# A change to a kernel

A Trainium2 kernel in raw Bass. Each change is traced through the code before it is run; then its result is given, and at the end why.

## The inputs

From the reference program:

~~~python
kernel_name = 'mk_perceiver_d1_seqx_r8_1e815f'
~~~

The reference program's inputs, by name, type and shape:

~~~text
x: float32 [64, 32, 128]
ctx_1024: float32 [64, 257, 128]
mask_Bx1xSxS2_ik1: int32 [64, 1, 32, 257]
L0_xattn_w_out: float32 [128, 128]
L0_xattn_b_out: float32 [128]
L0_attn_Wq: float32 [128, 128]
L0_attn_bq: float32 [128]
L0_attn_Wk: float32 [128, 128]
L0_attn_bk: float32 [128]
L0_attn_Wv: float32 [128, 128]
L0_attn_bv: float32 [128]
L0_attn_Wo: float32 [128, 128]
L0_attn_norm_w: float32 [8]
L0_ffn_Wr: float32 [128, 8]
L0_ffn_W1: float32 [8, 128, 512]
L0_ffn_b1: float32 [8, 512]
L0_ffn_W2: float32 [8, 512, 128]
L0_ffn_b2: float32 [8, 128]
~~~

## The kernel

This version passes the check below. Parts that the changes do not touch are left out, as marked.

~~~python
import concourse.bass as bass
from concourse import mybir
from contextlib import ExitStack
import numpy as np
B, S, D = 64, 32, 128
SK = 257
H, DH = 16, 8
# ... lines 8 to 14 stand in the diff
ETF = 6
LN_EPS = 1e-5
RMS_EPS = float(np.finfo(np.float32).eps)
XSCALE = float(np.float32(1.0) / np.sqrt(np.float32(D)))
BIG = 1.0035028776097996e22
CONST_PARTS = [("ident", P), ("head16", H), ("head4", 4), ("hsame", 32), ("causal", S), ("cos", DH), ("sin", DH),
               ("before", P), ("ones", P), ("pick", GB * P), ("diag16", 16), ("tileno", ET), ("rev", E), ("fill", NT)]
# ... lines 22 to 26 left out
def const_table():
# ... lines 28 to 45 left out
    pick = np.zeros((P, GB, P))
# ... lines 47 to 57 left out
def perceiver_block(nc, x, ctx, mask, w_out_t, b_out, wqkv_t, bqkv, wo_t, norm_w, wr, w1, b1, w2, b2, consts, out, xs_dram, ys_dram):
# ... lines 59 to 61 left out
    AX = mybir.AxisListType
    ds = bass.ds
    stack = ExitStack()
    with stack:
        def sb(name, shape, dt=fp32):
            return stack.enter_context(nc.sbuf_tensor(name, shape, dt))
        def sem(name):
            return stack.enter_context(nc.semaphore(name))
        def after(eng, s, value):
            if isinstance(value, int) and value <= 0:
                return
            eng.wait_ge(s, value)
        C = sb("C", [P, CONST_N])
        def const(name, rows=P):
            lo, hi = CONST_AT[name]
            return C[0:rows, lo:hi]
        ident = const("ident")
        X = sb("X", [P, NT, D])
        XB = sb("XB", [P, NT, D])
        bout_bc = sb("bout_bc", [P, D])
        wout_sb = sb("wout_sb", [P, D])
# ... lines 83 to 89 stand in the diff
        pick_bf = sb("pick_bf", [P, GB, P], bf16)
        area = [sb(f"area{k}", [P, 4096]) for k in range(2)]
        KN, PN = GB * SK, 4 * (SK + 1)
        attn_area = sb("attn_area", [P, 2 * KN + 2 * PN])
        V = [area[1][:, 2048 + 1024 * u:3072 + 1024 * u].rearrange("p (k b d) -> p k b d", k=2, b=GB) for u in range(2)]
# ... lines 95 to 99 left out
        QB = [area[0][:, 2048 * u:2048 * (u + 1)].rearrange("p (b h q) -> p b h q", b=GB, h=H) for u in range(2)]
# ... lines 101 to 106 left out
        PLS = sb("PLS", [16, P])
        VLX = sb("VLX", [16, GB, P])
        PT = [[area[1][:, 1024 * k + 512 * v:1024 * k + 512 * v + 512] for v in range(2)] for k in range(2)]
        OSB = sb("OSB", [P, 512])
# ... lines 111 to 122 stand in the diff
        QS = [attn_area[:, GB * H * S * u:GB * H * S * (u + 1)].rearrange("p (b n) -> p b n", b=GB) for u in range(2)]
        PS = [sb(f"PS{u}", [P, H * S]) for u in range(2)]
        PM = [sb(f"PM{u}", [P, H * S]) for u in range(2)]
        OM2 = [sb(f"OM2{u}", [P, 4, P]) for u in range(2)]
# ... lines 127 to 148 left out
        R = stack.enter_context(nc.psum_tensor("R", [P, 4, 512], fp32))
        T, O, M = ([stack.enter_context(nc.psum_tensor(f"T{k}", [P, 512], fp32)) for k in range(2)],
                   stack.enter_context(nc.psum_tensor("O", [P, 512], fp32)),
                   stack.enter_context(nc.psum_tensor("M", [P, 512], fp32)))
        c_in = sem("c_in"); x_in = sem("x_in"); kl_in = sem("kl_in"); vl_in = sem("vl_in"); w_in = sem("w_in"); wb_in = sem("wb_in")
        moe_in = sem("moe_in")
        v_in = [[sem(f"v_in{h}{u}") for u in range(2)] for h in range(2)]
        mk_in = [sem(f"mk_in{u}") for u in range(2)]
        ln_st = sem("ln_st"); ln_a = sem("ln_a"); ln_b = sem("ln_b"); ln_c = sem("ln_c"); ln_var = sem("ln_var"); ln_eps = sem("ln_eps"); ln_pow = sem("ln_pow"); ln_rs = sem("ln_rs")
        mh_set = sem("mh_set"); xb_ready = sem("xb_ready"); pk_ready = sem("pk_ready")
        ktl_tr = sem("ktl_tr"); ktl_all = sem("ktl_all")
        rows_done = sem("rows_done"); max_done = sem("max_done"); exp_done = sem("exp_done")
        tr0 = sem("tr0"); tr1 = sem("tr1"); ev0 = sem("ev0"); ev1 = sem("ev1"); pv_done = sem("pv_done")
        mb_ready = sem("mb_ready"); xh_ready = sem("xh_ready"); ktl_ready = sem("ktl_ready")
        kt_tr = sem("kt_tr"); kt_ready = sem("kt_ready"); qt_tr = sem("qt_tr"); qt_ready = sem("qt_ready"); qb_ready = sem("qb_ready")
        plc = sem("plc"); plt = sem("plt"); pl_ready = sem("pl_ready"); vlx_ready = sem("vlx_ready"); left_done = sem("left_done")
        rz_done = sem("rz_done"); a_ready = sem("a_ready"); zm_done = sem("zm_done"); osb_ready = sem("osb_ready"); om_ready = sem("om_ready")
# ... lines 166 to 172 stand in the diff
        y2_done = sem("y2_done"); x2_done = sem("x2_done")
        xm_ready = sem("xm_ready"); xm_tr = sem("xm_tr"); xmt_ready = sem("xmt_ready"); lg_done = sem("lg_done"); lg_tiles = sem("lg_tiles")
        dve_step = sem("dve_step"); le_in = sem("le_in"); le_ready = sem("le_ready"); oh_ready = sem("oh_ready"); cnt_done = sem("cnt_done"); slot_ready = sem("slot_ready"); te_ready = sem("te_ready")
        scattered = sem("scattered"); xc_ready = sem("xc_ready"); xs_in0 = sem("xs_in0"); xs_in1 = sem("xs_in1")
        xs_tr = sem("xs_tr"); xst_ready = sem("xst_ready"); up_done = sem("up_done"); hb_ready = sem("hb_ready"); hg_ready = sem("hg_ready")
        ht_tr = sem("ht_tr"); ht_ready = sem("ht_ready"); down_done = sem("down_done"); ys_ready = sem("ys_ready"); ys_out = sem("ys_out")
        yg_in = [sem(f"yg_in{t}") for t in range(NT)]; res_ready = sem("res_ready"); out_sent = sem("out_sent")
        block = stack.enter_context(nc.Block())
        def tiles(eng, body, count=NT):
            body(0, 0)
            body(1, 1)
            with eng.Fori(1, count // 2) as i:
                body(2 * i, 0)
                body(2 * i + 1, 1)
            if count % 2:
                body(count - 1, 0)
        def attention_stages(eng, body):
# ... lines 190 to 198 left out
            body(NT, 0, cur=False)
            body(NT + 1, 1, cur=False, mid=False)
            body(NT + 2, 0, cur=False, mid=False)
        def expert_stages(eng, body):
            def stage(j, u):
                if isinstance(j, int):
                    body(j, u, j < ET, 1 <= j <= ET, 2 <= j <= ET + 1, j >= 3)
                else:
                    body(j, u, True, True, True, True)
            for j in range(ETF):
                stage(j, j % 2)
            with eng.Fori(ETF // 2, ET // 2) as i:
                stage(2 * i, 0)
                stage(2 * i + 1, 1)
# ... lines 213 to 225 stand in the diff
        def _(sp):
            sp.dma_start(C[:, :], consts).then_inc(c_in, 16)
            sp.dma_start(X[:, :, :], x.rearrange("(t b) q d -> (b q) t d", b=GB)).then_inc(x_in, 16)
            sp.dma_start(kl_rows[:, :], ctx[:, SK - 1, :]).then_inc(kl_in, 16)
            def rows_of(v, n):
                return v.rearrange("(a n) -> a n", a=1).broadcast_to([P, n])
            def group(G, u, cur, nxt, prev):
                if nxt:
                    w = 1 - u
                    after(sp, mb_ready, G)
                    sp.dma_start(MK[w][:, :], mask[ds(4 * (G + 1), GB), 0, :, :].rearrange("b q k -> (b q) k")).then_inc(mk_in[w], 16)
                    for half in range(2):
                        after(sp, pv_done, 4 * G - 2 + 2 * half)
                        src = ctx[ds(4 * (G + 1) + 2 * half, 2), :, :]
# ... lines 240 to 242 left out
                if isinstance(G, int) and G == -1:
                    sp.dma_start(bout_bc[:, :], b_out.rearrange("(a n) -> a n", a=1).broadcast_to([P, D])).then_inc(wb_in, 16)
                    sp.dma_start(wout_sb[:, :], w_out_t).then_inc(w_in, 16)
                    sp.dma_start(wqkv_sb[:, :], wqkv_t).then_inc(bw_in, 16)
                    sp.dma_start(wo_sb[:, :], wo_t).then_inc(bw_in, 16)
                    sp.dma_start(bqkv_bc[:, :], rows_of(bqkv, 3 * D)).then_inc(bw_in, 16)
                    sp.dma_start(nw_bc[:, :], rows_of(norm_w, DH)).then_inc(bw_in, 16)
                    sp.dma_start(wr_sb[:, :], wr).then_inc(bw_in, 16)
# ... lines 251 to 253 left out
                    sp.dma_start(xs_dram.rearrange("(j p) d -> p j d", p=P), zrow[:, :].rearrange("p (a d) -> p a d", a=1).broadcast_to([P, ET, D])).then_inc(xs_zero, 16)
                    for b in range(GB):
                        sp.dma_start(VLR[4 * b:4 * b + 4, :, :],
                                     ctx.rearrange("(t b) k d -> b k t d", b=GB)[b:b + 1, SK - 1, :, :].broadcast_to([4, NT, D])).then_inc(vl_in, 16)
# ... lines 258 to 272 left out
        @block.vector
        def _(dve):
            def ln_stats(r):
# ... lines 276 to 292 stand in the diff
            dve.wait_ge(c_in, 16)
            nc.vector.tensor_copy(pick_bf[:, :, :], const("pick").rearrange("p (b n) -> p b n", b=GB)).then_inc(pk_ready, 1)
            dve.wait_ge(ktl_tr, 1)
            nc.vector.tensor_copy(KTL[:, :], T[0][:, 0:B]).then_inc(ktl_all, 1)
            dve.wait_ge(ktl_all, 1)
            nc.vector.tensor_tensor(XB[:, :, :], X[:, :, :], bout_bc[:, :].rearrange("p (a d) -> p a d", a=1).broadcast_to([P, NT, D]), ALU.add).then_inc(xb_ready, 1)
# ... lines 299 to 304 stand in the diff
                        for pair in range(2):
# ... lines 306 to 316 stand in the diff
                        nc.vector.tensor_copy(PT[1][(s + 1) % 2][:, :], T[1][:, :]).then_inc(ev1, 1)
                    if s == 0 and nxt:
                        after(dve, rows_done, 16 * G)
                        dve.wait_ge(mk_in[w], 8 * (G + 3 - w))
                        nc.vector.tensor_scalar(MB[w][:, :], MK[w][:, :], 0.0, -BIG, ALU.is_equal, ALU.mult).then_inc(mb_ready, 1)
                        nc.vector.tensor_copy(KT[w][:, :, SK - 1], KTL[:, ds(4 * (G + 1), GB)]).then_inc(ktl_ready, 1)
# ... lines 323 to 328 stand in the diff
                        dve.wait_ge(plt, G)
# ... lines 330 to 335 stand in the diff
                    if s == 1 and nxt:
                        dve.wait_ge(qt_tr, G + 2)
                        after(dve, qb_ready, 4 * (G + 1))
                        nc.vector.tensor_copy(QT[:, :], M[:, P:2 * P]).then_inc(qt_ready, 1)
                    if s == 2 and prev:
                        dve.wait_ge(zm_done, G)
                        dve.wait_ge(osb_ready, G)
# ... lines 343 to 393 stand in the diff
                    dve.wait_ge(z_done, t - 2)
                    after(dve, y2_done, t - 4)
                    nc.vector.tensor_tensor(OM2[v][:, :, :].rearrange("p h (b q) -> p b h q", b=GB), R[:, :, 0:P].rearrange("p b (h q) -> p b h q", h=4),
                                            const("head4").rearrange("p (a h c) -> p a h c", a=1, c=1).broadcast_to([P, GB, 4, S]), ALU.mult).then_inc(om2_ready, 1)
                if cur:
                    dve.wait_ge(kq_ready, t + 1)
                    after(dve, s_done, t - 1)
                    for b in (2, 3):
                        nc.vector.tensor_tensor(QS[u][:, b, :].rearrange("p (h q) -> p h q", h=H),
                                                KQ[u][:, P + b * S:P + (b + 1) * S].rearrange("p (a q) -> p a q", a=1).broadcast_to([P, H, S]),
                                                const("head16").rearrange("p (h a) -> p h a", a=1).broadcast_to([P, H, S]), ALU.mult).then_inc(qsd_ready, 1)
                if mid:
                    dve.wait_ge(ps_ready, t)
                    after(dve, z_done, t - 2)
                    nc.vector.tensor_tensor(PM[v][:, :].rearrange("p (h q) -> p h q", q=S), PS[v][:, :].rearrange("p (h q) -> p h q", q=S),
                                            const("causal").rearrange("p (a q) -> p a q", a=1).broadcast_to([P, 16, S]), ALU.mult).then_inc(pm_ready, 1)
                if end:
                    dve.wait_ge(y2_done, t - 2)
                    nc.vector.tensor_tensor(X[:, one(t - 3), :], M[:, 0:D].rearrange("p (a d) -> p a d", a=1), XB[:, one(t - 3), :], ALU.add).then_inc(x2_done, 1)
                    dve.wait_ge(x2_done, t - 2)
                    nc.vector.bn_stats(stats[:, one(t - 3), :], X[:, one(t - 3), :]).then_inc(ln_st, 1)
# ... lines 415 to 424 stand in the diff
            def step(ins):
                count[0] += 1
                ins.then_inc(dve_step, 1)
                dve.wait_ge(dve_step, count[0])
            TT, TS, RED = nc.vector.tensor_tensor, nc.vector.tensor_scalar, nc.vector.tensor_reduce
            def per_e(v):
                return v[:, :].rearrange("p (t a) -> p t a", a=1).broadcast_to([P, NT, E])
            dve.wait_ge(lg_done, NT)
            step(nc.vector.tensor_copy(LG[:, :, :], O[:, 0:NT * E].rearrange("p (t e) -> p t e", e=E)))
            step(RED(r1[:, :], LG[:, :, :], AX.X, ALU.max))
            TT(LE[:, :, :], LG[:, :, :], per_e(r1), ALU.subtract).then_inc(le_in, 1)
            dve.wait_ge(le_ready, 1)
            step(RED(r2[:, :], LP[:, :, :], AX.X, ALU.add))
# ... lines 438 to 445 left out
            nc.vector.tensor_copy(SL[:, :, :], M[:, 0:NT * E].rearrange("p (t e) -> p t e", e=E)).then_inc(dve_step, 1)
# ... lines 447 to 477 left out
            def expert(j, u, cur, up, turn, down):
                v = 1 - u
                if up:
# ... lines 481 to 483 left out
                    nc.vector.tensor_tensor(HB[v][:, :].rearrange("p (a f) -> p a f", a=1), R[:, v:v + 1, :], B1[:, one(e), :], ALU.add).then_inc(hb_ready, 1)
                if down:
                    e = dve.value_load(te[0:1, one(j - 3)], min_val=0, max_val=E - 1)
                    dve.wait_ge(down_done, j - 2)
                    nc.vector.tensor_tensor(YS[:, one(j - 3), :], (O, M)[v][:, 0:D].rearrange("p (a d) -> p a d", a=1), B2[:, one(e), :], ALU.add).then_inc(ys_ready, 1)
            expert_stages(dve, expert)
            for t in range(NT):
                dve.wait_ge(yg_in[t], 16)
                nc.vector.scalar_tensor_tensor(YG[:, t, :], YG[:, t, :], pmax[:, t:t + 1], X[:, t, :], ALU.mult, ALU.add).then_inc(res_ready, 1)
        @block.scalar
        def _(act):
            def group(G, u, cur, nxt, prev):
                w = 1 - u
                for s in range(GB):
                    n = 4 * G + s
                    if s == 2 and prev:
                        act.wait_ge(left_done, G)
                        nc.scalar.activation(OSB[:, :], O[:, :], ACT.Copy).then_inc(osb_ready, 1)
                    if cur:
                        after(act, tr1, n - 1)
                        after(act, plc, n - 1)
                        for g in range(4):
                            act.wait_ge(max_done, 2 * n + g // 2 + 1)
                            nc.scalar.activation(PR[s % 2][:, g, 0:SK], R[:, g, 0:SK], ACT.Exp, bias=NM[s % 2][:, g:g + 1],
                                                 accum_out=ZS[u][:, 4 * s + g:4 * s + g + 1]).then_inc(exp_done, 1)
                    if (cur if s else prev):
                        act.wait_ge(tr0, n)
                        after(act, pv_done, n - 2)
                        nc.scalar.activation(PT[0][(s + 1) % 2][:, :], T[0][:, :], ACT.Copy).then_inc(ev0, 1)
                    if s == 0 and cur:
                        act.wait_ge(kt_tr, 2 * G + 2)
                        nc.scalar.activation(KT[u][:, 2:4, 0:2 * P], M[:, :].rearrange("p (b k) -> p b k", b=2), ACT.Copy).then_inc(kt_ready, 1)
                    if s == 3 and nxt:
# ... lines 517 to 532 stand in the diff
                    act.wait_ge(qk_tr, t + 1)
                    after(act, s_done, t - 1)
                    nc.scalar.activation(KQ[u][:, :], O[:, 0:2 * P], ACT.Copy).then_inc(kq_ready, 1)
                if mid:
                    after(act, z_done, t - 2)
                    nc.scalar.activation(VS[v][:, :].rearrange("p (a d) -> p a d", a=1), QKV[:, one(t - 1), 2 * D:3 * D], ACT.Copy).then_inc(vs_ready, 1)
                    act.wait_ge(s_done, t)
                    after(act, pm_ready, t - 2)
                    nc.scalar.activation(PS[v][:, :], T[v][:, :], ACT.Square, scale=1.0 / DH).then_inc(ps_ready, 1)
            attention_stages(act, attend)
            def router_in(t, u):
                act.wait_ge(xm_tr, t + 1)
                after(act, lg_done, t - 1)
                nc.scalar.activation(XNT[u][:, :], T[u][:, 0:P], ACT.Copy).then_inc(xmt_ready, 1)
# ... lines 547 to 549 left out
            def expert(j, u, cur, up, turn, down):
                v = 1 - u
                if cur:
                    act.wait_ge(xs_tr, j + 1)
                    after(act, up_done, j - 1)
                    nc.scalar.activation(XST[u][:, :], T[u][:, 0:P], ACT.Copy).then_inc(xst_ready, 1)
# ... lines 556 to 559 left out
                if turn:
                    act.wait_ge(ht_tr, j - 1)
                    after(act, down_done, j - 3)
                    nc.scalar.activation(HT[u][:, :, :], R[:, 2 + u, :].rearrange("p (c n) -> p c n", c=FC), ACT.Copy).then_inc(ht_ready, 1)
            expert_stages(act, expert)
        @block.gpsimd
        def _(pool):
            nc.gpsimd.memset(zrow[:, :], 0.0).then_inc(zr_set, 1)
# ... lines 568 to 574 stand in the diff
            pool.wait_ge(vl_in, 64)
            def group(G, u, cur, nxt, prev):
                w = 1 - u
                for s in range(GB):
                    n = 4 * G + s
                    if cur:
                        pool.wait_ge(exp_done, 4 * n + 4)
                        nc.gpsimd.tensor_tensor(PLG[u][:, 4 * s:4 * s + 4], PR[s % 2][:, :, SK - 1], const("ones")[:, 0:4], ALU.mult).then_inc(plc, 1)
                    if s == 0 and prev:
                        nc.gpsimd.tensor_tensor(VLX[:, :, :].rearrange("p b (g c) -> p b g c", g=4),
# ... lines 585 to 590 stand in the diff
                            after(pool, rows_done, 16 * G)
                        for b in (2 * s - 4, 2 * s - 3):
                            nc.gpsimd.tensor_tensor(QB[w][:, b, :, :],
# ... lines 594 to 622 stand in the diff
                    for b in (0, 1):
                        nc.gpsimd.tensor_tensor(QS[u][:, b, :].rearrange("p (h q) -> p h q", h=H),
# ... lines 625 to 632 stand in the diff
                nc.gpsimd.indirect_dma_start(xs_dram, bass.IndirectOffsetOnAxis(ap=slot[:, t:t + 1].bitcast(u32), axis=0), XB[:, t, :], None).then_inc(scattered, 16)
            pool.wait_ge(xs_in0, 16)
            def expert(j, u, cur, up, turn, down):
                if cur:
                    if isinstance(j, int) and j == ETF - 1:
                        pool.wait_ge(xs_in1, 16)
                    after(pool, xs_tr, j - 1)
                    nc.gpsimd.tensor_tensor(XC[u][:, :].rearrange("p (a d) -> p a d", a=1), XS[:, one(j), :],
                                            const("ones").rearrange("p (a d) -> p a d", a=1), ALU.mult).then_inc(xc_ready, 1)
# ... lines 642 to 646 left out
        def _(pe):
            pe.wait_ge(c_in, 16)
            pe.wait_ge(kl_in, 16)
            nc.tensor.transpose(T[0][:, 0:B], kl_rows[:, :], ident[0:B, 0:B]).then_inc(ktl_tr, 1)
# ... lines 651 to 653 left out
            def group(G, u, cur, nxt, prev):
                w = 1 - u
                for s in range(GB):
                    n = 4 * G + s
                    if cur:
# ... lines 659 to 661 left out
                        if s in (0, 2):
                            pe.wait_ge(kt_ready, 2 * G + 1 + s // 2)
                        pe.wait_ge(qb_ready, n + 1)
                        for g in range(4):
                            after(pe, exp_done, 4 * n - 3 + g)
                            nc.tensor.matmul(R[:, g, 0:SK], QB[u][:, s, 4 * g:4 * g + 4, :], KT[u][:, s, :], start=True, stop=False)
                            nc.tensor.matmul(R[:, g, 0:SK], pick_bf[:, s, :], MB[u][:, :], start=False, stop=True).then_inc(rows_done, 1)
# ... lines 669 to 688 left out
                    if s == 0 and cur:
                        pe.wait_ge(v_in[1][u], 16 * (G + 2 - u))
                        for b in range(2):
                            for kt in range(2):
                                last = nc.tensor.transpose(M[:, (2 * b + kt) * P:(2 * b + kt + 1) * P], V[u][:, kt, b + 2, :], ident)
                        last.then_inc(kt_tr, 1)
                    if s == 3 and nxt:
                        after(pe, x1_done, G)
                        if not prev:
                            pe.wait_ge(qt_ready, G + 2)
                        pe.wait_ge(v_in[0][w], 16 * (G + 3 - w))
                        for b in range(2):
                            for kt in range(2):
# ... lines 702 to 707 stand in the diff
                            pe.wait_ge(x1_done, G - 1)
# ... lines 709 to 714 stand in the diff
                    if s == 2 and prev:
# ... lines 716 to 721 stand in the diff
                    if (cur if s >= 2 else prev):
                        pe.wait_ge(ev0, n - 1)
                        pe.wait_ge(ev1, n - 1)
                        if s == 2 and prev:
# ... lines 726 to 728 left out
                        for kt in range(2):
                            for g in range(4):
                                last = nc.tensor.matmul(O[32 * g:32 * g + 32, b * P:(b + 1) * P], vv[:, kt, b, 32 * g:32 * g + 32],
# ... lines 732 to 756 stand in the diff
                if mid:
                    pe.wait_ge(kq_ready, t)
                    after(pe, ps_ready, t - 2)
                    pe.wait_ge(qsd_ready, 2 * t)
                    pe.wait_ge(qsp_ready, 2 * t)
                    for b in range(GB):
                        last = nc.tensor.matmul(T[v][32 * b:32 * b + 32, :], KQ[v][:, 32 * b:32 * b + 32], QS[v][:, b, :], start=True, stop=True)
                    last.then_inc(s_done, 1)
                zs = (isinstance(t, int) and 2 <= t <= NT + 1) or not isinstance(t, int)
# ... lines 766 to 771 left out
                if end:
                    for h in range(4):
                        last = nc.tensor.matmul(M[:, 0:D], OM2[v][:, h, :], wo_sb[:, :], start=(h == 0), stop=(h == 3))
                    last.then_inc(y2_done, 1)
                if zs:
                    for b in range(GB):
                        for g in range(4):
                            last = nc.tensor.matmul(R[32 * g:32 * g + 32, b, 0:P], VS[u][32 * b:32 * b + 32, 32 * g:32 * g + 32],
# ... lines 780 to 782 left out
            def logits(t, u):
                pe.wait_ge(xmt_ready, t + 1)
                nc.tensor.matmul(O[:, ds(E * t, E)], XNT[u][:, :], wr_sb[:, :], start=True, stop=True).then_inc(lg_done, 1)
# ... lines 786 to 792 stand in the diff
            logits(NT - 1, 1)
            pe.wait_ge(oh_ready, 1)
            onehot = OH[:, :, :].rearrange("p t e -> p (t e)")
            nc.tensor.matmul(M[:, 0:NT * E], const("before"), onehot, start=True, stop=True)
            nc.tensor.matmul(T[0][:, 0:NT * E], const("ones"), onehot, start=True, stop=True).then_inc(cnt_done, 1)
            pe.wait_ge(wexp_in, 96)
            pe.wait_ge(te_ready, 1)
            def expert(j, u, cur, up, turn, down):
                v = 1 - u
                if cur:
                    pe.wait_ge(xc_ready, j + 1)
                    after(pe, xst_ready, j - 1)
                    nc.tensor.transpose(T[u][:, 0:P], XC[u][:, :], ident).then_inc(xs_tr, 1)
                if up:
# ... lines 807 to 809 left out
                    nc.tensor.matmul(R[:, v, :], XST[v][:, :], W1S[:, one(e), :], start=True, stop=True).then_inc(up_done, 1)
# ... lines 811 to 852 left out
~~~

## The check

Each version is built for the chip and then run in the instruction-level simulator with its race detector on. The run must end, and the outputs must be finite and agree with the reference within bounds. A version can fail by a data race, a semaphore race, a deadlock, NaN or inf, wrong values, a read of memory that it has not written, or a refusal by the build. The simulator fills memory that was never written with NaN and refuses most reads of bytes that still belong to an earlier tile.

## Change 1, to the kernel above

~~~diff
--- before.py
+++ after.py
@@ -8,7 +8,6 @@
 P = 128
 GB = P // S
 NT = B // GB
-TC = 4
 E, F = 8, 512
 FC = F // P
 ET = (B * S) // P + E - 1
@@ -83,7 +82,7 @@
         stats = sb("stats", [P, NT, 6])
         s1 = sb("s1", [P, NT]); s2 = sb("s2", [P, NT]); s3 = sb("s3", [P, NT]); s4 = sb("s4", [P, NT]); s5 = sb("s5", [P, NT])
         mean = sb("mean", [P, NT]); var = sb("var", [P, NT]); rstd = sb("rstd", [P, NT])
-        mhalf = sb("mhalf", [P, NT])
+        mhalf = sb("mhalf", [P, 2 * H])
         kl_rows = sb("kl_rows", [B, D])
         KTL = sb("KTL", [P, B])
         VLR = sb("VLR", [16, NT, D])
@@ -111,12 +110,11 @@
         OM = sb("OM", [P, 4, P])
         wqkv_sb = sb("wqkv_sb", [P, 3 * D]); bqkv_bc = sb("bqkv_bc", [P, 3 * D]); wo_sb = sb("wo_sb", [P, D]); nw_bc = sb("nw_bc", [P, DH])
         cosw = sb("cosw", [P, DH]); sinw = sb("sinw", [P, DH])
-        XN = [sb(f"XN{u}", [P, D]) for u in range(2)]
+        XN = sb("XN", [P, D]); XM = [sb(f"XM{u}", [P, D]) for u in range(2)]
         XNT = [sb(f"XNT{u}", [P, P]) for u in range(2)]
         QKV = sb("QKV", [P, NT, 3 * D])
-        SQ = area[0][:, :].rearrange("p (t n) -> p t n", t=NT)
-        QKC = area[1][:, :].rearrange("p (t n) -> p t n", t=NT)
-        MS = sb("MS", [P, NT * 2 * H]); RN = sb("RN", [P, NT * 2 * H]); RT = sb("RT", [P, NT * 2 * H])
+        SQ = sb("SQ", [P, 2 * D]); QKC = sb("QKC", [P, 2 * D]); SN = sb("SN", [P, 2 * D])
+        MQ = sb("MQ", [P, 2 * H]); MS = sb("MS", [P, 2 * H]); RN = sb("RN", [P, 2 * H])
         QKR = [sb(f"QKR{u}", [P, 2 * D]) for u in range(2)]
         VS = [sb(f"VS{u}", [P, D]) for u in range(2)]
         KQ = [sb(f"KQ{u}", [P, 2 * P]) for u in range(2)]
@@ -166,7 +164,7 @@
         y_done = sem("y_done"); x1_done = sem("x1_done")
         bw_in = sem("bw_in"); wexp_in = sem("wexp_in"); zr_set = sem("zr_set"); xs_zero = sem("xs_zero"); cw_ready = sem("cw_ready")
         xn_ready = sem("xn_ready"); xn_tr = sem("xn_tr"); xnt_ready = sem("xnt_ready"); qkv_done = sem("qkv_done"); qkv_ready = sem("qkv_ready"); xr_ready = sem("xr_ready")
-        sq_ready = sem("sq_ready"); ms_sum = sem("ms_sum"); ms_ready = sem("ms_ready"); rt_ready = sem("rt_ready"); rn_step = sem("rn_step"); qkn_ready = sem("qkn_ready")
+        sq_ready = sem("sq_ready"); ms_sum = sem("ms_sum"); ms_ready = sem("ms_ready"); rn_ready = sem("rn_ready"); rot_ready = sem("rot_ready"); qkn_ready = sem("qkn_ready")
         sin_ready = sem("sin_ready"); cos_ready = sem("cos_ready")
         qkr_ready = sem("qkr_ready"); vs_ready = sem("vs_ready"); qk_tr = sem("qk_tr"); kq_ready = sem("kq_ready"); qsd_ready = sem("qsd_ready"); qsp_ready = sem("qsp_ready")
         s_done = sem("s_done"); ps_ready = sem("ps_ready"); pm_ready = sem("pm_ready"); z_done = sem("z_done"); om2_ready = sem("om2_ready")
@@ -213,13 +211,17 @@
             for j in range(ET // 2 * 2, ET + 3):
                 stage(j, j % 2)
         def groups(eng, body):
-            body(-1, 1, False, True, False)
-            body(0, 0, True, True, False)
-            with eng.Fori(0, (NT - 2) // 2) as i:
-                body(2 * i + 1, 1, True, True, True)
-                body(2 * i + 2, 0, True, True, True)
-            body(NT - 1, 1, True, False, True)
-            body(NT, 0, False, False, True)
+            def stage(G):
+                body(G, G % 2, 0 <= G < NT, -1 <= G < NT - 1, 1 <= G <= NT)
+            for G in range(-1, 5):
+                stage(G)
+            with eng.Fori(0, (NT - 6) // 2) as i:
+                body(2 * i + 5, 1, True, True, True)
+                body(2 * i + 6, 0, True, True, True)
+            for G in range(NT - 1, NT + 4):
+                stage(G)
+        def behind(G, lag):
+            return not isinstance(G, int) or 0 <= G - lag < NT
         def one(expr):
             return ds(expr, 1)
         @block.sync
@@ -276,17 +278,19 @@
                 if r == 0:
                     for t in range(NT):
                         nc.vector.bn_stats(stats[:, t, :], X[:, t, :]).then_inc(ln_st, 1)
-                dve.wait_ge(ln_st, NT * (r + 1))
-                me, ve, mo, vo = (stats[:, :, k] for k in (1, 2, 4, 5))
-                nc.vector.tensor_tensor(s1[:, :], me, mo, ALU.add).then_inc(ln_a, 1)
-                nc.vector.tensor_tensor(s2[:, :], me, mo, ALU.subtract).then_inc(ln_a, 1)
-                nc.vector.tensor_tensor(s3[:, :], ve, vo, ALU.add).then_inc(ln_a, 1)
-                dve.wait_ge(ln_a, 3 * (r + 1))
-                nc.vector.tensor_scalar(mean[:, :], s1[:, :], 0.5, None, ALU.mult).then_inc(ln_b, 1)
-                nc.vector.tensor_tensor(s4[:, :], s2[:, :], s2[:, :], ALU.mult).then_inc(ln_b, 1)
-                nc.vector.tensor_scalar(s5[:, :], s3[:, :], 1.0 / D, LN_EPS, ALU.mult, ALU.add).then_inc(ln_b, 1)
-                dve.wait_ge(ln_b, 3 * (r + 1))
-                nc.vector.scalar_tensor_tensor(var[:, :], s4[:, :], 0.25, s5[:, :], ALU.mult, ALU.add).then_inc(ln_var, 1)
+                ln_moments(ds(0, NT), NT * (r + 1), 0 if r == 0 else NT + 1)
+            def ln_moments(t, seen, before):
+                dve.wait_ge(ln_st, seen)
+                me, ve, mo, vo = (stats[:, t, k] for k in (1, 2, 4, 5))
+                nc.vector.tensor_tensor(s1[:, t], me, mo, ALU.add).then_inc(ln_a, 1)
+                nc.vector.tensor_tensor(s2[:, t], me, mo, ALU.subtract).then_inc(ln_a, 1)
+                nc.vector.tensor_tensor(s3[:, t], ve, vo, ALU.add).then_inc(ln_a, 1)
+                dve.wait_ge(ln_a, 3 * before + 3)
+                nc.vector.tensor_scalar(mean[:, t], s1[:, t], 0.5, None, ALU.mult).then_inc(ln_b, 1)
+                nc.vector.tensor_tensor(s4[:, t], s2[:, t], s2[:, t], ALU.mult).then_inc(ln_b, 1)
+                nc.vector.tensor_scalar(s5[:, t], s3[:, t], 1.0 / D, LN_EPS, ALU.mult, ALU.add).then_inc(ln_b, 1)
+                dve.wait_ge(ln_b, 3 * before + 3)
+                nc.vector.scalar_tensor_tensor(var[:, t], s4[:, t], 0.25, s5[:, t], ALU.mult, ALU.add).then_inc(ln_var, 1)
             dve.wait_ge(x_in, 16)
             ln_stats(0)
             dve.wait_ge(wb_in, 16)
@@ -299,6 +303,11 @@
             dve.wait_ge(ln_rs, 1)
             def group(G, u, cur, nxt, prev):
                 w = 1 - u
+                if isinstance(G, int) and G == 2:
+                    dve.wait_ge(bw_in, 80)
+                    nc.vector.tensor_tensor(cosw[:, :], const("cos"), nw_bc[:, :], ALU.mult).then_inc(cw_ready, 1)
+                    nc.vector.tensor_tensor(sinw[:, :], const("sin"), nw_bc[:, :], ALU.mult).then_inc(cw_ready, 1)
+                    dve.wait_ge(cw_ready, 2)
                 for s in range(GB):
                     n = 4 * G + s
                     if cur:
@@ -306,11 +315,15 @@
                             dve.wait_ge(rows_done, 4 * n + 2 * pair + 2)
                             nc.vector.tensor_reduce(NM[s % 2][:, 2 * pair:2 * pair + 2], R[:, 2 * pair:2 * pair + 2, 0:SK],
                                                     AX.X, ALU.max, negate=True).then_inc(max_done, 1)
+                    if s == 1 and behind(G, 3):
+                        dve.wait_ge(qkv_done, G - 2)
+                        nc.vector.tensor_tensor(QKV[:, one(G - 3), :], M[:, 0:3 * D].rearrange("p (a n) -> p a n", a=1), bqkv_bc[:, :].rearrange("p (a n) -> p a n", a=1), ALU.add).then_inc(qkv_ready, 1)
                     if s == 3 and prev:
                         dve.wait_ge(y_done, G)
                         nc.vector.tensor_tensor(X[:, one(G - 1), :], M[:, 0:D].rearrange("p (a d) -> p a d", a=1), XB[:, one(G - 1), :], ALU.add).then_inc(x1_done, 1)
                         dve.wait_ge(x1_done, G)
                         nc.vector.bn_stats(stats[:, one(G - 1), :], X[:, one(G - 1), :]).then_inc(ln_st, 1)
+                        ln_moments(one(G - 1), NT + G, G)
                     if (cur if s else prev):
                         dve.wait_ge(tr1, n)
                         after(dve, pv_done, n - 2)
@@ -323,6 +336,32 @@
                         after(dve, qt_tr, G + 1)
                         nc.vector.tensor_scalar(XH[:, :], X[:, one(G + 1), :], mean[:, one(G + 1)], rstd[:, one(G + 1)],
                                                 ALU.subtract, ALU.mult).then_inc(xh_ready, 1)
+                    if s == 0 and behind(G, 2):
+                        dve.wait_ge(ln_rs, G)
+                        nc.vector.tensor_scalar(XN[:, :], X[:, one(G - 2), :], mean[:, one(G - 2)], rstd[:, one(G - 2)], ALU.subtract, ALU.mult).then_inc(xn_ready, 1)
+                        dve.wait_ge(xn_ready, G - 1)
+                        nc.vector.tensor_tensor(XB[:, one(G - 2), :], X[:, one(G - 2), :], XN[:, :].rearrange("p (a d) -> p a d", a=1), ALU.add).then_inc(xr_ready, 1)
+                    if s == 0 and behind(G, 4):
+                        dve.wait_ge(rn_ready, G - 3)
+                        after(dve, sin_ready, G - 4)
+                        qk = QKV[:, one(G - 4), 0:2 * D].rearrange("p a (n d) -> p (a n) d", d=DH)
+                        qkc = QKC[:, :].rearrange("p (n d) -> p n d", d=DH)
+                        nc.vector.tensor_tensor(qkc, qk, RN[:, :].rearrange("p (n a) -> p n a", a=1).broadcast_to([P, 2 * H, DH]), ALU.mult).then_inc(qkn_ready, 1)
+                        dve.wait_ge(qkn_ready, G - 3)
+                        nc.vector.tensor_tensor(qk, qkc, cosw[:, :].rearrange("p (a d) -> p a d", a=1).broadcast_to([P, 2 * H, DH]), ALU.mult).then_inc(cos_ready, 1)
+                    if s == 2 and behind(G, 4):
+                        dve.wait_ge(sin_ready, G - 3)
+                        dve.wait_ge(cos_ready, G - 3)
+                        qk = QKV[:, one(G - 4), 0:2 * D].rearrange("p a (n two) -> p a n two", two=2)
+                        sn = SN[:, :].rearrange("p (a n two) -> p a n two", a=1, two=2)
+                        for odd in range(2):
+                            nc.vector.tensor_tensor(qk[:, :, :, odd], qk[:, :, :, odd], sn[:, :, :, 1 - odd], ALU.add).then_inc(rot_ready, 1)
+                    if s == 2 and behind(G, 3):
+                        dve.wait_ge(sq_ready, G - 2)
+                        nc.vector.tensor_reduce(MQ[:, :], SQ[:, :].rearrange("p (n d) -> p n d", d=DH), AX.X, ALU.add).then_inc(ms_sum, 1)
+                        dve.wait_ge(ms_sum, G - 2)
+                        after(dve, rn_ready, G - 3)
+                        nc.vector.tensor_scalar(MS[:, :], MQ[:, :], 1.0 / DH, RMS_EPS, ALU.mult, ALU.add).then_inc(ms_ready, 1)
                     if s == 1 and prev:
                         dve.wait_ge(exp_done, 16 * G)
                         nc.vector.reciprocal(RZ[:, :], ZS[w][:, :]).then_inc(rz_done, 1)
@@ -330,6 +369,11 @@
                         if nxt:
                             dve.wait_ge(qt_tr, G + 2)
                         nc.vector.tensor_copy(PLS[:, :], M[0:16, 0:P]).then_inc(pl_ready, 1)
+                    if s == 1 and behind(G, 2):
+                        dve.wait_ge(xn_tr, G - 1)
+                        after(dve, qkv_done, G - 2)
+                        nc.vector.tensor_copy(XNT[0][:, :], M[:, 2 * P:3 * P]).then_inc(xnt_ready, 1)
+                    if s == 1 and prev:
                         dve.wait_ge(rz_done, G)
                         nc.vector.tensor_tensor(A[:, :, :], RZ[:, :].rearrange("p (n a) -> p n a", a=1).broadcast_to([P, 16, 32]),
                                                 const("hsame").rearrange("p (a n) -> p a n", a=1).broadcast_to([P, 16, 32]), ALU.mult).then_inc(a_ready, 1)
@@ -343,51 +387,6 @@
                         nc.vector.tensor_tensor(OM[:, :, :].rearrange("p h (b q) -> p b h q", b=GB), OSB[:, :].rearrange("p (b h q) -> p b h q", b=GB, h=4),
                                                 M[:, :].rearrange("p (b h q) -> p b h q", b=GB, h=4), ALU.mult).then_inc(om_ready, 1)
             groups(dve, group)
-            dve.wait_ge(x1_done, NT)
-            ln_stats(1)
-            dve.wait_ge(ln_rs, 2)
-            dve.wait_ge(bw_in, 80)
-            nc.vector.tensor_tensor(cosw[:, :], const("cos"), nw_bc[:, :], ALU.mult).then_inc(cw_ready, 1)
-            nc.vector.tensor_tensor(sinw[:, :], const("sin"), nw_bc[:, :], ALU.mult).then_inc(cw_ready, 1)
-            def project_in(t, u):
-                after(dve, xn_tr, t - 1)
-                nc.vector.tensor_scalar(XN[u][:, :], X[:, one(t), :], mean[:, one(t)], rstd[:, one(t)], ALU.subtract, ALU.mult).then_inc(xn_ready, 1)
-                dve.wait_ge(xn_ready, t + 1)
-                nc.vector.tensor_tensor(XB[:, one(t), :], X[:, one(t), :], XN[u][:, :].rearrange("p (a d) -> p a d", a=1), ALU.add).then_inc(xr_ready, 1)
-                if not (isinstance(t, int) and t < 2):
-                    projected(t - 2, u)
-            def projected(t, u):
-                dve.wait_ge(qkv_done, t + 1)
-                nc.vector.tensor_tensor(QKV[:, one(t), :], R[:, u:u + 1, 0:3 * D], bqkv_bc[:, :].rearrange("p (a n) -> p a n", a=1), ALU.add).then_inc(qkv_ready, 1)
-            tiles(dve, project_in)
-            projected(NT - 2, 0)
-            projected(NT - 1, 1)
-            hd = "p (n d) -> p n d"
-            for c in range(NT // TC):
-                dve.wait_ge(sq_ready, c + 1)
-                nc.vector.tensor_reduce(RN[:, TC * 2 * H * c:TC * 2 * H * (c + 1)], SQ[:, TC * c:TC * (c + 1), :].rearrange("p t n -> p (t n)").rearrange(hd, d=DH), AX.X, ALU.add).then_inc(ms_sum, 1)
-            dve.wait_ge(ms_sum, NT // TC)
-            nc.vector.tensor_scalar(MS[:, :], RN[:, :], 1.0 / DH, RMS_EPS, ALU.mult, ALU.add).then_inc(ms_ready, 1)
-            dve.wait_ge(rt_ready, 1)
-            nc.vector.reciprocal(RN[:, :], RT[:, :]).then_inc(rn_step, 1)
-            dve.wait_ge(rn_step, 1)
-            nc.vector.tensor_tensor(RT[:, :], RN[:, :], RN[:, :], ALU.mult).then_inc(rn_step, 1)
-            dve.wait_ge(rn_step, 2)
-            nc.vector.tensor_tensor(RT[:, :], RT[:, :], MS[:, :], ALU.mult).then_inc(rn_step, 1)
-            dve.wait_ge(rn_step, 3)
-            nc.vector.tensor_scalar(RT[:, :], RT[:, :], -0.5, 1.5, ALU.mult, ALU.add).then_inc(rn_step, 1)
-            dve.wait_ge(rn_step, 4)
-            nc.vector.tensor_tensor(RN[:, :], RN[:, :], RT[:, :], ALU.mult).then_inc(rn_step, 1)
-            dve.wait_ge(rn_step, 5)
-            for c in range(NT // TC):
-                nc.vector.tensor_tensor(QKC[:, TC * c:TC * (c + 1), :].rearrange("p t (n d) -> p t n d", d=DH),
-                                        QKV[:, TC * c:TC * (c + 1), 0:2 * D].rearrange("p t (n d) -> p t n d", d=DH),
-                                        RN[:, 2 * H * TC * c:2 * H * TC * (c + 1)].rearrange("p (t n a) -> p t n a", t=TC, a=1).broadcast_to([P, TC, 2 * H, DH]),
-                                        ALU.mult).then_inc(qkn_ready, 1)
-                dve.wait_ge(qkn_ready, c + 1)
-                nc.vector.tensor_tensor(QKV[:, TC * c:TC * (c + 1), 0:2 * D].rearrange("p t (n d) -> p t n d", d=DH),
-                                        QKC[:, TC * c:TC * (c + 1), :].rearrange("p t (n d) -> p t n d", d=DH),
-                                        cosw[:, :].rearrange("p (a b d) -> p a b d", a=1, b=1).broadcast_to([P, TC, 2 * H, DH]), ALU.mult).then_inc(cos_ready, 1)
             def attend(t, u, first=False, cur=True, mid=True, end=True):
                 v = 1 - u
                 if end:
@@ -415,10 +414,10 @@
             attention_stages(dve, attend)
             dve.wait_ge(x2_done, NT)
             ln_stats(2)
-            dve.wait_ge(ln_rs, 3)
+            dve.wait_ge(ln_rs, NT + 2)
             def routed_in(t, u):
                 after(dve, xm_tr, t - 1)
-                nc.vector.tensor_scalar(XN[u][:, :], X[:, one(t), :], mean[:, one(t)], rstd[:, one(t)], ALU.subtract, ALU.mult).then_inc(xm_ready, 1)
+                nc.vector.tensor_scalar(XM[u][:, :], X[:, one(t), :], mean[:, one(t)], rstd[:, one(t)], ALU.subtract, ALU.mult).then_inc(xm_ready, 1)
                 nc.vector.tensor_scalar(XB[:, one(t), :], X[:, one(t), :], mean[:, one(t)], rstd[:, one(t)], ALU.subtract, ALU.mult).then_inc(xm_ready, 1)
             tiles(dve, routed_in)
             count = [0]
@@ -517,16 +516,6 @@
                         act.wait_ge(kt_tr, 2 * G + 3)
                         nc.scalar.activation(KT[w][:, 0:2, 0:2 * P], M[:, :].rearrange("p (b k) -> p b k", b=2), ACT.Copy).then_inc(kt_ready, 1)
             groups(act, group)
-            def transposed(t, u):
-                act.wait_ge(xn_tr, t + 1)
-                after(act, qkv_done, t - 1)
-                nc.scalar.activation(XNT[u][:, :], T[u][:, 0:P], ACT.Copy).then_inc(xnt_ready, 1)
-            tiles(act, transposed)
-            for c in range(NT // TC):
-                act.wait_ge(qkv_ready, TC * (c + 1))
-                nc.scalar.activation(SQ[:, TC * c:TC * (c + 1), :], QKV[:, TC * c:TC * (c + 1), 0:2 * D], ACT.Square).then_inc(sq_ready, 1)
-            act.wait_ge(ms_ready, 1)
-            nc.scalar.activation(RT[:, :], MS[:, :], ACT.Sqrt).then_inc(rt_ready, 1)
             def attend(t, u, first=False, cur=True, mid=True, end=True):
                 v = 1 - u
                 if cur:
@@ -568,7 +557,7 @@
             nc.gpsimd.memset(mhalf[:, :], -0.5).then_inc(mh_set, 1)
             pool.wait_ge(mh_set, 1)
             pool.wait_ge(ln_var, 1)
-            nc.gpsimd.tensor_tensor(s4[:, :], var[:, :], mhalf[:, :], ALU.pow).then_inc(ln_pow, 1)
+            nc.gpsimd.tensor_tensor(s4[:, :], var[:, :], mhalf[:, 0:NT], ALU.pow).then_inc(ln_pow, 1)
             pool.wait_ge(ln_pow, 1)
             nc.gpsimd.tensor_scalar(rstd[:, :], s4[:, :], XSCALE, None, ALU.mult).then_inc(ln_rs, 1)
             pool.wait_ge(c_in, 16)
@@ -585,6 +574,15 @@
                                                 VLR[:, one(G - 1), :].rearrange("p a (g c) -> p a g c", g=4).broadcast_to([16, GB, 4, 32]),
                                                 const("diag16", 16).rearrange("p (b g a) -> p b g a", b=GB, a=1).broadcast_to([16, GB, 4, 32]),
                                                 ALU.mult).then_inc(vlx_ready, 1)
+                    if s == 0 and behind(G, 4):
+                        pool.wait_ge(qkn_ready, G - 3)
+                        after(pool, rot_ready, 2 * (G - 4))
+                        nc.gpsimd.tensor_tensor(SN[:, :].rearrange("p (n d) -> p n d", d=DH), QKC[:, :].rearrange("p (n d) -> p n d", d=DH),
+                                                sinw[:, :].rearrange("p (a d) -> p a d", a=1).broadcast_to([P, 2 * H, DH]), ALU.mult).then_inc(sin_ready, 1)
+                    if s == 1 and behind(G, 3):
+                        pool.wait_ge(qkv_ready, G - 2)
+                        after(pool, ms_sum, G - 3)
+                        nc.gpsimd.tensor_tensor(SQ[:, :].rearrange("p (a n) -> p a n", a=1), QKV[:, one(G - 3), 0:2 * D], QKV[:, one(G - 3), 0:2 * D], ALU.mult).then_inc(sq_ready, 1)
                     if s >= 2 and nxt:
                         if s == 2:
                             pool.wait_ge(qt_ready, G + 2)
@@ -594,29 +592,24 @@
                                                     QT[:, b * S:(b + 1) * S].rearrange("p (a q) -> p a q", a=1).broadcast_to([P, H, S]),
                                                     const("head16").rearrange("p (h a) -> p h a", a=1).broadcast_to([P, H, S]),
                                                     ALU.mult).then_inc(qb_ready, 1)
+                if prev:
+                    pool.wait_ge(ln_var, G + 1)
+                    nc.gpsimd.tensor_tensor(rstd[:, one(G - 1)], var[:, one(G - 1)], mhalf[:, 0:1], ALU.pow).then_inc(ln_rs, 1)
+                if behind(G, 3):
+                    pool.wait_ge(ms_ready, G - 2)
+                    after(pool, qkn_ready, G - 3)
+                    nc.gpsimd.tensor_tensor(RN[:, :], MS[:, :], mhalf[:, :], ALU.pow).then_inc(rn_ready, 1)
             groups(pool, group)
-            pool.wait_ge(ln_var, 2)
-            nc.gpsimd.tensor_tensor(rstd[:, :], var[:, :], mhalf[:, :], ALU.pow).then_inc(ln_rs, 1)
-            pool.wait_ge(cw_ready, 2)
-            flat = "p t (n d) -> p (t n) d"
-            for c in range(NT // TC):
-                pool.wait_ge(qkn_ready, c + 1)
-                nc.gpsimd.tensor_tensor(SQ[:, TC * c:TC * (c + 1), :].rearrange(flat, d=DH), QKC[:, TC * c:TC * (c + 1), :].rearrange(flat, d=DH),
-                                        sinw[:, :].rearrange("p (a d) -> p a d", a=1).broadcast_to([P, TC * 2 * H, DH]), ALU.mult).then_inc(sin_ready, 1)
-            pool.wait_ge(sin_ready, NT // TC)
-            pool.wait_ge(cos_ready, NT // TC)
-            def rotate(t, u):
+            pool.wait_ge(rot_ready, 2 * NT)
+            def rotated(t, u):
                 after(pool, qk_tr, t - 1)
-                r = QKR[u][:, :].rearrange("p (a n two) -> p a n two", a=1, two=2)
-                c = QKV[:, one(t), 0:2 * D].rearrange("p a (n two) -> p a n two", two=2)
-                sn = SQ[:, one(t), :].rearrange("p a (n two) -> p a n two", two=2)
-                for odd in range(2):
-                    nc.gpsimd.tensor_tensor(r[:, :, :, odd], c[:, :, :, odd], sn[:, :, :, 1 - odd], ALU.add).then_inc(qkr_ready, 1)
+                nc.gpsimd.tensor_tensor(QKR[u][:, :].rearrange("p (a n) -> p a n", a=1), QKV[:, one(t), 0:2 * D],
+                                        const("pick")[:, 0:2 * D].rearrange("p (a n) -> p a n", a=1), ALU.bypass).then_inc(qkr_ready, 1)
             def attend(t, u, first=False, cur=True, mid=True, end=True):
                 if first:
-                    rotate(0, 0)
+                    rotated(0, 0)
                 if cur and not (isinstance(t, int) and t == NT - 1):
-                    rotate(t + 1, 1 - u)
+                    rotated(t + 1, 1 - u)
                 if cur:
                     pool.wait_ge(kq_ready, t + 1)
                     after(pool, s_done, t - 1)
@@ -625,8 +618,8 @@
                                                 KQ[u][:, P + b * S:P + (b + 1) * S].rearrange("p (a q) -> p a q", a=1).broadcast_to([P, H, S]),
                                                 const("head16").rearrange("p (h a) -> p h a", a=1).broadcast_to([P, H, S]), ALU.mult).then_inc(qsp_ready, 1)
             attention_stages(pool, attend)
-            pool.wait_ge(ln_var, 3)
-            nc.gpsimd.tensor_tensor(rstd[:, :], var[:, :], mhalf[:, :], ALU.pow).then_inc(ln_rs, 1)
+            pool.wait_ge(ln_var, NT + 2)
+            nc.gpsimd.tensor_tensor(rstd[:, :], var[:, :], mhalf[:, 0:NT], ALU.pow).then_inc(ln_rs, 1)
             pool.wait_ge(xs_zero, 16)
             pool.wait_ge(slot_ready, 1)
             for t in range(NT):
@@ -702,6 +695,8 @@
                                 last = nc.tensor.transpose(M[:, (2 * b + kt) * P:(2 * b + kt + 1) * P], V[w][:, kt, b, :], ident)
                         last.then_inc(kt_tr, 1)
                     if s == 1:
+                        if behind(G, 3):
+                            pe.wait_ge(qkv_ready, G - 2)
                         if cur:
                             pe.wait_ge(kt_ready, 2 * G + 2)
                         elif prev:
@@ -709,6 +704,9 @@
                     if s == 1 and nxt:
                         pe.wait_ge(xh_ready, G + 2)
                         nc.tensor.transpose(M[:, P:2 * P], XH[:, :], ident).then_inc(qt_tr, 1)
+                    if s == 1 and behind(G, 2):
+                        pe.wait_ge(xn_ready, G - 1)
+                        nc.tensor.transpose(M[:, 2 * P:3 * P], XN[:, :], ident).then_inc(xn_tr, 1)
                     if s == 1 and prev:
                         pe.wait_ge(plc, 4 * G)
                         nc.tensor.transpose(M[0:16, 0:P], PLG[w][:, :], ident).then_inc(plt, 1)
@@ -716,6 +714,8 @@
                         pe.wait_ge(a_ready, G)
                         if nxt:
                             pe.wait_ge(qt_ready, G + 2)
+                        if behind(G, 2):
+                            pe.wait_ge(xnt_ready, G - 1)
                         for b in range(GB):
                             last = nc.tensor.transpose(M[:, b * P:(b + 1) * P], A[:, 4 * b:4 * b + 4, :], ident)
                         last.then_inc(zm_done, 1)
@@ -732,25 +732,20 @@
                                                         PT[kt][s % 2][:, g * P:(g + 1) * P], start=(b == 0 and kt == 0), stop=False,
                                                         skip_group_check=True)
                         last.then_inc(pv_done, 1)
+                    if s == 0 and behind(G, 3):
+                        if isinstance(G, int) and G == 3:
+                            pe.wait_ge(bw_in, 80)
+                        pe.wait_ge(xnt_ready, G - 2)
+                        if cur:
+                            pe.wait_ge(kt_ready, 2 * G + 2)
+                        elif prev:
+                            pe.wait_ge(x1_done, G - 1)
+                        nc.tensor.matmul(M[:, 0:3 * D], XNT[0][:, :], wqkv_sb[:, :], start=True, stop=True).then_inc(qkv_done, 1)
             groups(pe, group)
-            pe.wait_ge(bw_in, 80)
-            def project_out(t, u):
-                pe.wait_ge(xnt_ready, t + 1)
-                after(pe, qkv_ready, t - 1)
-                nc.tensor.matmul(R[:, u, 0:3 * D], XNT[u][:, :], wqkv_sb[:, :], start=True, stop=True).then_inc(qkv_done, 1)
-            def project(t, u):
-                pe.wait_ge(xn_ready, t + 1)
-                after(pe, xnt_ready, t - 1)
-                nc.tensor.transpose(T[u][:, 0:P], XN[u][:, :], ident).then_inc(xn_tr, 1)
-                if not (isinstance(t, int) and t == 0):
-                    project_out(t - 1, 1 - u)
-            tiles(pe, project)
-            project_out(NT - 1, 1)
-            pe.wait_ge(qkv_ready, NT)
             def attend(t, u, first=False, cur=True, mid=True, end=True):
                 v = 1 - u
                 if cur:
-                    pe.wait_ge(qkr_ready, 2 * (t + 1))
+                    pe.wait_ge(qkr_ready, t + 1)
                     after(pe, kq_ready, t)
                     nc.tensor.transpose(O[:, 0:P], QKR[u][:, D:2 * D], ident)
                     nc.tensor.transpose(O[:, P:2 * P], QKR[u][:, 0:D], ident).then_inc(qk_tr, 1)
@@ -786,7 +781,7 @@
             def route(t, u):
                 pe.wait_ge(xm_ready, 2 * t + 1)
                 after(pe, xmt_ready, t - 1)
-                nc.tensor.transpose(T[u][:, 0:P], XN[u][:, :], ident).then_inc(xm_tr, 1)
+                nc.tensor.transpose(T[u][:, 0:P], XM[u][:, :], ident).then_inc(xm_tr, 1)
                 if not (isinstance(t, int) and t == 0):
                     logits(t - 1, 1 - u)
             tiles(pe, route)
~~~

### Trace

1. The hunks in order.
 - Constants: `TC` goes.
 - Buffers: `mhalf` becomes 32 wide. `XN` is single, `XM` is a new pair. `SQ`, `QKC` and `SN` are 256-wide buffers outside `area`; `MQ`, `MS`, `RN` are 32 wide; `RT` goes.
 - Semaphores: `rn_ready` and `rot_ready` replace `rt_ready` and `rn_step`.
 - `groups`: G runs -1..19, with `behind`.
 - Vector: `ln_moments` per tile; cosw/sinw at G=2; QKV evacuation from M; XN/XB; RMS scaling; rotation; XNT copy; the old phase is removed; `ln_rs` target NT+2; `XM`.
 - Scalar: the old phase is removed.
 - GpSimd: sin, square, two pow steps, `rotated` with `ALU.bypass`, new `ln_var` target.
 - TensorE: XN transpose to M[2P:3P], projection to M[0:384], new waits, the old phase is removed, and `qkr_ready` target t+1.

2. Loop range. P=128, GB=4, NT=16. Static G=-1..4, then `Fori(0, 5)` gives 5..14, then 15..19. Parities are right: 2i+5 has u=1 and 2i+6 has u=0. Lag 2 is active at G=2..17, lag 3 at 3..18, lag 4 at 4..19, so each covers tiles 0..15. `cur` ends at 15 and `prev` at 16. Groups 17..19 carry only lagged work.

3. Space and shapes. Removed MS/RN/RT were 3*2048 bytes. The new SQ/QKC/SN are 3072 bytes, MQ/MS/RN 384, mhalf adds 64, and XN/XM add 512. The total shrinks. M[:, 0:384] is 1536 bytes, inside one 2 KiB bank. GpSimd's new operands are all SBUF, QKV, SQ, QKC, SN, MS and RN among them. `const("pick")` is 512 wide, so 0:256 is in bounds and was loaded under `c_in`. The Trainium skill does not say whether GpSimd takes bypass in a two-tensor operation; this remains a small refusal risk.

4. LayerNorm counts. Does `ln_moments(one(G - 1), NT + G, G)` match? `ln_st` is 16 from the first round plus G. `ln_a` reaches 3(G+1)=3*before+3. `ln_var` reaches G+1, which GpSimd awaits before the rstd pow; `ln_rs` becomes G+1. Group G then waits `ln_rs` >= G for tile G-2, written in group G-1. At G=2: 2, right. At G=17: 17, right. The final round uses before=17, 48 for `ln_st`, `ln_var` 18 = NT+2 and `ln_rs` 18. These close.

5. XN and XNT. At G=2 s=0 Vector writes XN (`xn_ready` 1), TensorE transposes at s=1 (`xn_tr` 1), and Vector copies to XNT[0] (`xnt_ready` 1). The next write of XN in group 3 follows Vector's own `xn_tr` wait in group 2. The XNT copy waits `qkv_done` G-2, so the previous reader has finished. At G=3 the projection waits `xnt_ready` 1. This holds through G=18 with 16.

6. RMS and rotation. GpSimd squares after `qkv_ready` G-2; Vector reduces after `sq_ready` and writes MS after `rn_ready` G-3; GpSimd writes RN after `ms_ready` and `qkn_ready` G-3. Group G+1 reads RN after `rn_ready`. At G=4 the value needed is 1, from the end of group 3. QKC is rewritten after `sin_ready` G-4, SN after `rot_ready` 2(G-4). cosw and sinw complete at `cw_ready` 2 in group 2, and GpSimd's first sinw read at G=4 follows `qkn_ready`, later on Vector than that wait. All close.

7. Is there a cycle? TensorE's projection at the end of s=0 needs `xnt_ready` from the previous group and ACT's KT copy at s=0. Vector's evacuation at s=1 needs that projection and the s=1 score rows, which TensorE issues before its `qkv_ready` wait. Vector s=2 needs GpSimd's s=0 and s=1 work, which hangs on exps. GpSimd's end-of-group waits need Vector s=3 and s=2, after the QB work for the next group. No cycle shows in printed lines.

8. M in a middle group, G=7. At s=3 of group 6 TensorE does `after(pe, x1_done, G)` before the V transposes, so the y product was read. At s=0 of group 7 half 1 goes to M, and the projection waits `kt_ready` 16, that half's evacuation. At s=1 TensorE waits `qkv_ready` 5 before the XH, XN and PLG transposes. Vector writes PLS from M only after `plt` 7, the last of the three, so XNT and QT copies are clear of these writes. At s=2 TensorE waits `qt_ready` and `xnt_ready` before filling M. This trip closes.

9. M at the tail. At G=15 `nxt` is false, so s=3 has no `x1_done` wait after the y product. At G=16 `cur` is false and `prev` true: the projection takes `pe.wait_ge(x1_done, G - 1)`, value 15, covering group 15. Closed.

10. At G=17, what protects group 16's y product? The y matmul itself lies in left-out lines, but its place is fixed: Vector in group 16 s=3 waits `y_done` 16 and reads `M[:, 0:D]` for `x1_done` 16. With `nxt` false TensorE takes no `x1_done` wait there. In group 17 s=0, `behind(17, 3)` is true; `xnt_ready` >= 15 is required; `if cur` is false and `elif prev` is false as 17 > 16. The matmul then writes `M[:, 0:3 * D]`.

11. Does `xnt_ready` 15 imply the read? That increment is Vector's XNT copy in group 16 s=1, ahead of the s=3 read of M. The y product needs `om_ready` from s=2, also ahead of it. So TensorE holds nothing that follows `x1_done` 16. After the y matmuls it can start the projection at once, while Vector is only released by `y_done` 16 and reads the same columns 0:128 of the same bank. Nothing printed orders the read and the overwrite. The Trainium skill's PSUM page also makes a TensorE write beside a VectorE read of one bank and quadrant a collision.

12. Remaining tail. G=18 has `qkv_ready` 15 and `xnt_ready` 16 behind it, so M is free. Attention starts on `rot_ready` 32 through `rotated`; `qkr_ready` is now one per tile and matches t+1. `XM` pairs match the `xm_tr` wait.

13. Ranking. The unordered pair in group 17, projection write against the x1 read of M, is present on every schedule and met first. Corrupted tile 15 values may follow but come after the race. The bypass operand is the only earlier risk and is slight. The forecast is a data race on PSUM bank M.

Verdict before the run: it fails with a data race (chance of passing: 5 in 100).

### Result

The version was refused by the build.

~~~text
AssertionError: tensor_tensor on nc.gpsimd: bypass with in0 dt.float32, in1 dt.float32 and out dt.float32 has no Pool-engine datapath: with a floating-point out the Pool engine runs only pow, or add, subtract and mult on floating-point inputs (neuron-cc: NCC_IBIR766 "the Pool engine only supports pow/add/subtract/mult for float TensorTensor", or NCC_IXCG966 / NCC_IXCG083 when in0 is a 32- or 64-bit integer); use nc.vector.tensor_tensor
  line 620, in _: attention_stages(pool, attend)
  line 188, in attention_stages: body(0, 0, first=True, mid=False, end=False)
  line 610, in attend: rotated(0, 0)
  line 606, in rotated: nc.gpsimd.tensor_tensor(QKR[u][:, :].rearrange("p (a n) -> p a n", a=1), QKV[:, one(t), 0:2 * D],
~~~

## Trying a fix

The build refuses a Pool `tensor_tensor` with `bypass` on float32: with a floating-point output only pow, add, subtract and mult are accepted. The change wrote it in `rotated`, met first at `rotated(0, 0)`; step 3 held it only as a risk. The copy from `QKV` to `QKR[u]` must stay, so a repair has to supply an accepted operation. Mult by `const("ones")`, broadcast over two blocks of 128, is the form `XC` already uses. Steps 10 and 11 also leave a fault open that the refusal hid: in group 17 `cur` and `prev` are false, so the projection overwrites `M` without waiting for `x1_done` 16. The wait belongs on that projection: targets 15, 16 and 16 for groups 16, 17 and 18.

~~~diff
--- before.py
+++ after.py
@@ -604,6 +604,6 @@
             def rotated(t, u):
                 after(pool, qk_tr, t - 1)
-                nc.gpsimd.tensor_tensor(QKR[u][:, :].rearrange("p (a n) -> p a n", a=1), QKV[:, one(t), 0:2 * D],
-                                        const("pick")[:, 0:2 * D].rearrange("p (a n) -> p a n", a=1), ALU.bypass).then_inc(qkr_ready, 1)
+                nc.gpsimd.tensor_tensor(QKR[u][:, :].rearrange("p (b n) -> p b n", b=2), QKV[:, one(t), 0:2 * D].rearrange("p a (b n) -> p (a b) n", b=2),
+                                        const("ones").rearrange("p (a n) -> p a n", a=1).broadcast_to([P, 2, P]), ALU.mult).then_inc(qkr_ready, 1)
             def attend(t, u, first=False, cur=True, mid=True, end=True):
                 if first:
@@ -739,6 +739,6 @@
                         if cur:
                             pe.wait_ge(kt_ready, 2 * G + 2)
-                        elif prev:
-                            pe.wait_ge(x1_done, G - 1)
+                        else:
+                            pe.wait_ge(x1_done, min(G - 1, NT))
                         nc.tensor.matmul(M[:, 0:3 * D], XNT[0][:, :], wqkv_sb[:, :], start=True, stop=True).then_inc(qkv_done, 1)
             groups(pe, group)
~~~

Mult by 1.0 keeps every value and is accepted for float32; all three operands are 128 by 2 by 128, and `qkr_ready` still rises once per tile. The new wait asks for at most 16, which Vector reaches in group 16 after `y_done` 16, already issued by TensorE, so it adds no cycle. The main risk is an ordering of `M` or a reused area in left-out lines that the refusal hid. Chance of passing: 80 in 100.

The patched version passed the check.

The run confirms that the build accepts the multiply and that the version passes; it was not run on a chip. The patch cures the refusal and gives up no part of the change. The need for the new `x1_done` wait follows from the printed waits, but TensorE's y product and any waits beside it stand in left-out lines, and no run tested the new wait alone. The cause says of the two-block broadcast that it "is the form `XC` already uses"; `XC` multiplies by `const("ones")` over one block of 128, with no broadcast.

## Why change 1 failed

A Pool `tensor_tensor` on floats may only be pow, add, subtract or mult; the build's message gives this rule. The old `rotate` kept to it with `ALU.add`.

For the second fault, a write of `M` has to be ordered after Vector's last read of the bytes that it overwrites, and no printed wait orders the projection of group 17 so. Before the change the projection wrote `R` after the groups, so it never met that read.

On a chip. The build refuses this version, so no program exists and nothing reaches a chip.

The trace in hindsight. Step 3 reached the deciding line and said that bypass "remains a small refusal risk", and step 13 ranked it as slight. The printed code gave a reason for more suspicion: every other GpSimd `tensor_tensor` shown uses `ALU.mult`, `ALU.add` or `ALU.pow`, and the plain copy into `XC` is written as a multiply by `const("ones")`. Bypass was the only new kind of operation on that engine, and a refusal precedes any race.

Steps 10 and 11 found a real ordering gap, by the printed waits. The patched version does not have it, since its `else` branch waits for `x1_done` 16 in group 17. No run showed the failing version racing there.

Step 13 is false in calling the pair "met first" and in forecasting a data race as the result, since the build refused the version before it could run.

To carry over. When a change gives a GpSimd `tensor_tensor` with fp32 output a new ALU operation, check that it is pow, add, subtract or mult before tracing any ordering, because a refusal by the build comes before every race. An operation that no other instruction of that engine in the kernel uses deserves more than a small doubt.
